# A change to a kernel

A Trainium2 kernel in raw Bass. Each change is traced through the code before it is run; then its result is given, and at the end why.

## The kernel

This version passes the check below. Parts that the changes do not touch are left out, as marked.

~~~python
from contextlib import ExitStack
import math
import numpy as np
import concourse.bass as bass
from concourse import mybir
ALU = mybir.AluOpType
ACT = mybir.ActivationFunctionType
AX = mybir.AxisListType
F32 = mybir.dt.float32
F16 = mybir.dt.float16
BF16 = mybir.dt.bfloat16
I32 = mybir.dt.int32
P = 128
# ... lines 14 to 20 left out
class Batch:
    def __init__(self, loop, offset, buffers, half=None, back=None):
        self.loop, self.offset, self.buffers, self.half, self.back = loop, offset, buffers, half, back
        self.rows = slice(0, 4) if half is None else slice(2 * half, 2 * half + 2)
        self.columns = slice(128 * self.rows.start, 128 * self.rows.stop)
        self.tiles = range(self.rows.start, self.rows.stop)
        self.last_part = 1 if half is None else half
        self.number = buffers * loop + offset
        self.slot = offset % buffers
        self.turn = loop + offset // buffers
        self.loads = self.number + (2 if buffers == 1 else 0)
        self.made = self.number + (1 if buffers == 1 else 0)
    def other(self, distance):
        return Batch(self.loop, self.offset + distance, self.buffers)
    @property
    def done(self):
# ... lines 37 to 43 stand in the diff
    **dict.fromkeys(("xT", "lat", "q", "k", "v", "q_split", "k_split"), "pre"),
# ... lines 45 to 51 stand in the diff
STEPS = 32
TENSOR_STEPS = {
    1: [("z", 0, 0), ("z", 1, 0), ("pv_end", 3, 0)], 3: [("xT", 0, 0), ("pv_end", 3, 1)], 5: [("xT", 1, 0), ("pv_end", 3, 2)],
# ... lines 55 to 66 stand in the diff
    8: [("heads_end", 3)], 10: [("lat", 0), ("q_split", 0), ("z_moments",)],
    15: [("x1_low", 0), ("x1_low", 1), ("k_split", 0), ("den_invert",), ("k_split", 1)], 17: [("v", 0)],
    18: [("heads", 0), ("act_scales",)], 20: [("v", 1), ("x_stats",), ("x_moments",), ("q_split", 1)], 25: [("heads", 1)],
    26: [("quantize",)], 27: [("y", 0)], 28: [("y", 1), ("y_stats",), ("y_moments",), ("heads", 2)],
# ... lines 71 to 89 stand in the diff
    ("x1_moments", 2, None), ("z_stats", 3, None), ("den_invert", 1, None), ("z_moments", 3, None), ("x1_low", 2, None, 0),
    ("x1_low", 2, None, 1), ("act_scales", 2, None), ("quantize", 2, None), ("y", 1, None, 0), ("y_stats", 1, 0), ("y_moments", 1, 0),
    ("y", 1, None, 1), ("y_stats", 1, 1), ("x1_make", 1, 0), ("y_moments", 1, 1), ("z", 2, None, 0), ("x1_stats", 1, 0),
    ("x1_moments", 1, 0), ("z", 2, None, 1), ("x1_make", 1, 1), ("x1_stats", 1, 1), ("x1_moments", 1, 1), ("z_stats", 2, None),
    ("z_moments", 2, None), ("x1_low", 1, 0, 0), ("x1_low", 1, 1, 1), ("act_scales", 1, 0), ("act_scales", 1, 1), ("quantize", 1, 0),
    ("quantize", 1, 1), ("z", 1, None, 0), ("z_stats", 1, 0), ("z_moments", 1, 0), ("z", 1, None, 1), ("z_stats", 1, 1),
    ("z_moments", 1, 1),
]
POOL_CLOSING = [
    ("x1_apply", 2, None), ("rstd4", 3, None), ("add_out", 3, None), ("heads_normalize", 1, 0), ("heads_normalize", 1, 1),
    ("rstd2", 1, 0), ("rstd2", 1, 1), ("x1_apply", 1, 0), ("x1_apply", 1, 1), ("rstd4", 2, None), ("add_out", 2, None), ("rstd4", 1, 0),
    ("rstd4", 1, 1), ("add_out", 1, 0), ("add_out", 1, 1),
# ... lines 102 to 108 stand in the diff
    table, age = {}, [0, 0, 0]
    for n, (stage, part, _) in enumerate(ORDER_ALL, 1):
        if (stage, part) in table:
            continue
        if stage in ("k", "v"):
# ... lines 114 to 117 left out
            table[stage, part] = age.index(min(age))
            age[table[stage, part]] = n
    return table
BANK = bank_table()
# ... lines 122 to 128 stand in the diff
CLOSING_BANKS = 7
CLOSING_BANK = closing_banks()
# ... lines 131 to 137 stand in the diff
OFF_UNITS = (
    ((0, RISE, 1, 3, 0), (1, FALL, 0, 1, 384)),
    ((1, RISE, 2, 2, 0), (2, FALL, 0, 2, 256)),
    ((2, RISE, 3, 1, 0), (3, FALL, 0, 3, 128)),
# ... lines 142 to 161 left out
):
    B, S, D = x.shape
    LAT = W_down.shape[1]
    H = 16
    HD = D // H
    DC = D // P
    T = S // P
# ... lines 169 to 178 left out
    with ExitStack() as ctx:
        def sb(name, shape, dt=F32):
            return ctx.enter_context(nc.sbuf_tensor(name, shape, dt))
        def sem(name):
# ... lines 183 to 185 left out
        misc_ps = ctx.enter_context(nc.psum_tensor("misc_ps", [P, 3, S], F32))
        def tokens(bank):
            return whole(bank).rearrange("p (t n) -> p t n", t=2)
        def whole(bank):
            return misc_ps[:, bank, :] if bank < 3 else scores_ps[:, bank - 3, :]
# ... lines 191 to 198 stand in the diff
            at = (tile - ver) * P
            return ver, slice(at, at + tiles * P)
        wq = sb("wq", [P, DC, D])
# ... lines 202 to 207 left out
        ident_bf = sb("ident_bf", [P, P], BF16)
# ... lines 209 to 215 left out
        zero = sb("zero", [P, 1])
# ... lines 217 to 221 left out
        xT = sb("xT", [P, DC, S])
# ... lines 223 to 245 left out
        q_int = x1_hl[:, 0].rearrange("p c n -> p (c n)").bitcast(BF16).rearrange("p (t n) -> p t n", t=T)
        q_intT = x1_hl[:, 1].rearrange("p c n -> p (c n)").bitcast(BF16).rearrange("p (c n) -> p c n", c=DC)
# ... lines 248 to 253 left out
                      var_eps=sb(f"ln{n}_var_eps", [P, T]), root=sb(f"ln{n}_root", [P, T]), rstd=sb(f"ln{n}_rstd", [P, T]),
                      neg_mean=sb(f"ln{n}_neg_mean", [P, T]), shift=sb(f"ln{n}_shift", [P, T]))
              for n in (1, 2, 3, 4)}
# ... lines 257 to 262 stand in the diff
        q_full, q_head = q_flat[:, 0:DC * S].rearrange("p (c n) -> p c n", c=DC), q_flat[:, DC * S:(DC + 1) * S]
        k_full, k_head = k_flat[:, 0:DC * S].rearrange("p (c n) -> p c n", c=DC), k_flat[:, DC * S:(DC + 1) * S]
        row_max = absmax
# ... lines 266 to 284 left out
        tern_o = weight_in(q_int)
# ... lines 286 to 298 left out
        first_loaded, second_loaded, rest_loaded, constants = map(sem, ("first_loaded", "second_loaded", "rest_loaded", "constants"))
        ffn_loaded = sem("ffn_loaded")
        setup_dve, setup_pe, setup_act = map(sem, ("setup_dve", "setup_pe", "setup_act"))
        x_loaded = sem("x_loaded")
        res_loaded, out_stored = sem("res_loaded"), sem("out_stored")
        ln_stats, ln_moments, ln_eps_added, ln_rstd, ln_ready = (
            {n: sem(f"ln{n}_{what}") for n in ln} for what in ("stats_done", "moments_done", "eps_added", "rstd_done", "ready"))
        in_psum = {s: sem(f"{s}_in_psum") for s in PARTS}
        taken = {s: sem(f"{s}_taken") for s in PARTS}
        def part_count(stage, b, part):
# ... lines 309 to 314 stand in the diff
            "z_var_scaled", "z_rstd", "z_shift", "square_ready", "ws_steps", "g_max_raw"))
        den_ready, heads_compacted = sem("den_ready"), sem("heads_compacted")
        q_stored, k_stored = [sem("q_stored0"), sem("q_stored1")], [sem("k_stored0"), sem("k_stored1")]
        rep_spread = [sem("rep_spread0"), sem("rep_spread1")]
        scores_ready, diag_decayed, off_probs, diag_probs, pv_done, heads_taken = map(sem, (
            "scores_ready", "diag_decayed", "off_probs", "diag_probs", "pv_done", "heads_taken"))
        den_gathered, den_inverted, den_returned, den_spread_done, heads_ready = map(sem, (
            "den_gathered", "den_inverted", "den_returned", "den_spread_done", "heads_ready"))
        g_copied, g_scored, g_clamped, g_decayed, g_max, g_probs, g_turned, g_probsT, g_pv, g_taken = map(sem, (
# ... lines 324 to 337 left out
        def run_pipeline(eng, iteration, enter_loop=None):
            def one(i):
                iteration(0, i, {group: 0 <= i + distance < B for group, distance in DISTANCE_OF.items()})
# ... lines 341 to 343 left out
            with eng.Fori(0, (B - 6) // 2) as loop:
# ... lines 345 to 348 left out
            for i in range(B - 2, B):
                one(i)
        def closing(back, half=None):
            return Batch(0, B - back, 2, half, back)
        @block.sync
        def _(sp):
# ... lines 355 to 369 left out
            for dst, src in first:
                sp.dma_start(dst, src).then_inc(first_loaded, 16)
            sp.wait_ge(first_loaded, 16 * FIRST)
            for dst, src in second:
                sp.dma_start(dst, src).then_inc(second_loaded, 16)
            for dst, src in rest:
                sp.dma_start(dst, src).then_inc(rest_loaded, 16)
            def gather_den(b, heads_done, opened=0):
                sp.wait_ge(heads_done, opened + count(HQ, b, HQ))
                for g in range(4):
                    row = W32 * g + HD
                    sp.dma_start(den_dram[0, :, g], heads[row:row + 1, :, :]).then_inc(den_gathered, 16)
            def pack_den(b):
                sp.wait_ge(den_gathered, count(64, b, 64))
                packed = den_dram[0].rearrange("a g (s c) -> (a g s) c", s=8)
                sp.dma_start(den_packed[:], packed).then_inc(den_ready, 16)
            def compact(b, half, heads_done, opened=0):
                sp.wait_ge(heads_done, opened + count(HQ, b, 2 * (half + 1)))
                for g in range(4):
                    row = 64 * half + HD * g
                    sp.dma_start(heads_c[row:row + HD], heads[W32 * g:W32 * g + HD, 2 * half:2 * half + 2, :])\
                        .then_inc(heads_compacted, 16)
            def return_den(b):
                sp.wait_ge(den_inverted, b.number + 1)
                packed = den_dram[1].rearrange("a g (s c) -> (a g s) c", s=8)
                sp.dma_start(packed, den_inv[:]).then_inc(den_returned, 16)
            def spread_den(b):
                sp.wait_ge(den_returned, count(16, b, 16))
                for half in range(2):
                    for g in range(4):
                        row = 64 * half + HD * g
                        src = den_dram[1, 2 * half:2 * half + 2, g].unsqueeze(0).to_broadcast([HD, 2, S])
                        sp.dma_start(den_spread[row:row + HD], src).then_inc(den_spread_done, 16)
# ... lines 403 to 408 stand in the diff
            def store_k(b, c):
                sp.wait_ge(split_done, count(len(SPLITS), b, SPLITS.index(("k", c)) + 1))
                sp.dma_start(k_dram[c], k_hl[:, c]).then_inc(k_stored[c], 16)
            def spread(b, c):
                scored = STEPS * (c + 1) // 2
                if not (isinstance(b.number, int) and b.number == 0):
                    sp.wait_ge(scores_ready, count(STEPS, b.other(-1), scored))
                sp.wait_ge(q_stored[c], 16 * (b.number + 1))
# ... lines 417 to 419 left out
                for again in range(2):
                    sp.dma_start(q_rep[again:P:2, mine].rearrange("p a v n -> p a (v n)"), q_rows).then_inc(rep_spread[c], 16)
                sp.wait_ge(k_stored[c], 16 * (b.number + 1))
# ... lines 423 to 429 stand in the diff
                b = Batch(loop, offset, 2)
                for group, step, *part in SYNC_STEPS:
                    if present[group]:
                        if step == "compact" and part[0] == 0 and present["a"]:
                            sp.wait_ge(in_psum["y"], part_count("y", b.other(-1), 1))
                        steps[step](b.other(DISTANCE_OF[group]), *part)
            def opening_batch(b):
                store_q(b, 0)
                store_k(b, 0)
                spread(b, 0)
                store_k(b, 1)
                store_q(b, 1)
            opening_batch(Batch(0, 0, 2))
            def fast_path():
                run_pipeline(sp, iteration)
                for step, back, half, *part in SYNC_CLOSING:
                    steps[step](closing(back, half), *part)
                sp.wait_ge(out_stored, OPEN + 16 * (B + 1))
            def general_path():
                for c in range(DC):
                    sp.wait_ge(q_stored[c], 16)
                    sp.wait_ge(k_stored[c], 16)
                with sp.Fori(0, B) as i:
                    b = Batch(i, 0, 1)
                    gather_den(b, g_taken, OPEN)
                    compact(b, 0, g_taken, OPEN)
                    compact(b, 1, g_taken, OPEN)
# ... lines 457 to 462 stand in the diff
        @block.tensor
        def _(pe):
            mm = nc.tensor.matmul
            holder = [None] * CLOSING_BANKS
            def await_taken(stage, part, b):
                opened = OPEN if stage == "z" else 0
                if not (isinstance(b.number, int) and b.number < 0):
                    pe.wait_ge(taken[stage], opened + part_count(stage, b, part))
            def claim(stage, part, b, bank=None):
                bank = bank_of(stage, part, b) if bank is None else bank
                if holder[bank] is not None and holder[bank] != (stage, part, b):
                    await_taken(*holder[bank])
                holder[bank] = (stage, part, b)
                return bank
            def xT_stage(b, part, piece):
                pe.wait_ge(xn_ready, b.loads + 1)
                bank = claim("xT", part, b)
                for t in range(T):
                    ins = nc.tensor.transpose(misc_ps[:, bank, t * P:(t + 1) * P], xn[:, t, part * P:(part + 1) * P], ident[:])
                ins.then_inc(in_psum["xT"], 1)
            def lat_stage(b, part, piece):
                bank = claim("lat", part, b)
                pe.wait_ge(taken["xT"], part_count("xT", b, 1))
                for c in range(DC):
                    for half in range(2):
                        ins = mm(misc_ps[LAT * half:LAT * (half + 1), bank, 0:S // 2], w_lat[:, c, :],
                                 xT[:, c, half * S // 2:(half + 1) * S // 2], start=(c == 0), stop=(c == DC - 1))
                ins.then_inc(in_psum["lat"], 1)
            def q_stage(b, part, piece):
                if piece == 0:
                    claim("q", part, b)
                    pe.wait_ge(taken["xT"], part_count("xT", b, 1))
                ins = mm(misc_ps[:, BANK["q", part], :], wq[:, piece, part * P:(part + 1) * P], xT[:, piece, :],
                         start=(piece == 0), stop=(piece == DC - 1))
                if piece == DC - 1:
                    ins.then_inc(in_psum["q"], 1)
            def k_stage(b, part, piece):
                bank = claim("k", part, b)
                claim("k", part, b, bank + 1)
                pe.wait_ge(taken["lat"], part_count("lat", b, 0))
                for half in range(2):
                    rows = slice(LAT * half, LAT * (half + 1))
                    ins = mm(misc_ps[:, bank + half, (1 - half) * S // 2:(2 - half) * S // 2], w_up_k[rows, part * P:(part + 1) * P],
                             latT[rows, :], start=True, stop=True)
                ins.then_inc(in_psum["k"], 1)
            def v_stage(b, part, piece):
                bank = claim("v", 0, b)
                claim("v", 1, b, bank + 1)
                pe.wait_ge(taken["lat"], part_count("lat", b, 0))
                for n in range(2):
                    for half in range(2):
                        rows = slice(LAT * half, LAT * (half + 1))
                        ins = mm(tokens(bank + half)[:, n, :], latT[rows, n * P:(n + 1) * P], w_up_v[rows, :], start=True, stop=True)
                        if n == 1:
                            ins.then_inc(in_psum["v"], 1)
            def y_stage(b, part, piece):
                if piece == 0:
                    pe.wait_ge(heads_ready, b.done)
                    claim("y", part, b)
                t = 2 * part + piece
                for c in range(DC):
                    ins = mm(tokens(bank_of("y", part, b))[:, piece, :], heads_c[:, c, t * P:(t + 1) * P], wo[:, c, :],
                             start=(c == 0), stop=(c == DC - 1))
                if piece == 1:
                    ins.then_inc(in_psum["y"], 1)
            def x1T_stage(b, part, piece):
                pe.wait_ge(x1n_ready, b.done)
                bank = claim("x1T", part, b)
                if b.half is not None:
                    for t in b.tiles:
                        for c in range(DC):
                            ins = nc.tensor.transpose(tokens(bank)[:, c, (t % 2) * P:(t % 2 + 1) * P], x1n[:, t, c * P:(c + 1) * P], ident[:])
                    ins.then_inc(in_psum["x1T"], 1)
                    return
                for t in range(T):
                    ins = nc.tensor.transpose(whole(bank)[:, t * P:(t + 1) * P], x1n[:, t, part * P:(part + 1) * P], ident[:])
                ins.then_inc(in_psum["x1T"], 1)
            def xh_stage(b, part, piece):
                bank = claim("xh", part, b)
                pe.wait_ge(taken["x1T"], part_count("x1T", b, b.last_part))
                for n in range(2):
                    t = 2 * part + n
                    for c in range(DC):
                        for hl in range(2):
# ... lines 547 to 562 stand in the diff
                        ins = mm(tokens(bank)[:, n, :], q_intT[:, c, t * P:(t + 1) * P], ternary[:, c, :],
                                 start=(c == 0), stop=(c == DC - 1))
                ins.then_inc(in_psum["z"], 1)
            def emptied(b, h):
# ... lines 567 to 571 left out
            def scores(b, h, first):
# ... lines 573 to 582 left out
                for kt, kv, qv, qt, n, at in blocks:
                    for par in range(2):
                        rows = slice(64 * par, 64 * par + 64)
                        kv_, k_cols = columns(kv, kt)
                        qv_, q_cols = columns(qv, qt, n)
                        ins = mm(scores_ps[:, place + par, at:at + n * P], k_rep[rows, pair, kv_, k_cols],
                                 q_rep[rows, pair, qv_, q_cols], start=True, stop=True)
                ins.then_inc(scores_ready, 1)
            def pv(b, quad, kt):
                if kt == 0:
                    pe.wait_ge(diag_probs, count(HQ, b, quad + 1))
                    if quad == 0:
                        pe.wait_ge(taken["v"], part_count("v", b, 1))
                    if not (isinstance(b.number, int) and b.number == 0 and quad == 0):
                        pe.wait_ge(heads_taken, count(HQ, b, quad))
                for g in range(4):
                    at = (4 * quad + g) * VDIM
                    ins = mm(heads_ps[W32 * g:W32 * (g + 1), :], v_sb[:, b.slot, kt, at:at + W32],
# ... lines 601 to 607 stand in the diff
                for h in range(STEPS):
                    if own:
                        if h == 0:
                            pe.wait_ge(rep_spread[0], 16 * SPREADS * (b.number + 1))
                        if h == STEPS // 2:
                            pe.wait_ge(rep_spread[1], 16 * SPREADS * (b.number + 1))
                        scores(b, h, not post_a)
                    for stage, part, piece in TENSOR_STEPS.get(h, []):
                        if present[GROUP[stage]]:
                            stages[stage](b.other(DISTANCE[stage]), part, piece)
            def enter_loop(loop, b):
                for held in holder[:3]:
                    await_taken(*held)
                for stage, part, _ in ORDER_ALL:
                    before = b.other(DISTANCE[stage] - 1)
                    holder[BANK[stage, part]] = (stage, part, before)
                    if stage == "k":
                        holder[BANK[stage, part] + 1] = (stage, part, before)
                    if stage == "v":
                        holder[BANK[stage, part] + 1] = (stage, 1, before)
# ... lines 628 to 654 left out
            def turn_ternary():
                pe.wait_ge(rest_loaded, 16 * REST)
                pe.wait_ge(setup_dve, 3)
                for oc in range(DC):
                    for ic in range(DC):
                        nc.tensor.transpose(scores_ps[:, 0, :].bitcast(BF16).rearrange("p (c n) -> p c n", c=DC)[:, ic, oc * P:(oc + 1) * P],
                                            tern_o[:, oc, ic * P:(ic + 1) * P], ident_bf[:])
# ... lines 662 to 664 left out
            def opening_batch(b):
# ... lines 666 to 670 left out
                for piece in range(2):
                    q_stage(b, 0, piece)
# ... lines 673 to 680 left out
                for piece in range(2):
                    q_stage(b, 1, piece)
# ... lines 683 to 685 left out
            def fast_path():
                run_pipeline(pe, iteration, enter_loop)
                for stage, back, half, part, piece in TENSOR_CLOSING:
                    stages[stage](closing(back, half), part, piece)
            def general_path():
                for stage, parts in PARTS.items():
                    if GROUP[stage] == "pre":
                        pe.wait_ge(taken[stage], parts)
                with pe.Fori(0, B) as i:
                    b = Batch(i, 0, 1)
                    pe.wait_ge(taken["z"], OPEN + 2 * b.number)
                    holder[:] = [None] * CLOSING_BANKS
                    for stage, part, piece in GENERAL_ORDER["before"]:
                        stages[stage](b, part, piece)
# ... lines 700 to 720 left out
                    for stage, part, piece in GENERAL_ORDER["after"]:
                        stages[stage](b, part, piece)
            both_paths(pe, fast_path, general_path)
        @block.scalar
        def _(act):
            def x1T_take(b, part):
                act.wait_ge(in_psum["x1T"], part_count("x1T", b, part))
                if b.half is not None:
                    nc.scalar.activation(x1_hl[:, 0, :, b.columns], tokens(bank_of("x1T", part, b)), ACT.Copy).then_inc(x1_high, 1)
                    return
                nc.scalar.activation(x1_hl[:, 0, part, :], whole(bank_of("x1T", part, b)), ACT.Copy).then_inc(x1_high, 1)
            def load_x(b, part):
                if not (isinstance(b.number, int) and b.number == 0):
                    act.wait_ge(xn_ready, b.number)
                nc.scalar.dma_start(x_in[:], x_tok[b.number]).then_inc(x_loaded, 16)
            def load_res(b, part):
                if not (isinstance(b.number, int) and b.number == 0):
                    act.wait_ge(x1_ready, b.number)
                nc.scalar.dma_start(x_res[:], x_tok[b.number]).then_inc(res_loaded, 16)
            def round_x(b, t):
                if t == b.rows.start:
                    act.wait_ge(inv_ready, b.done)
                    if b.buffers == 2 and not (isinstance(b.number, int) and b.number == 0):
                        act.wait_ge(ffn_normed, b.number)
                ins = nc.scalar.activation(ffn[:, t, :], tokens(bank_of("xh", t // 2, b))[:, t % 2, :], ACT.Identity, bias=magic[:],
# ... lines 746 to 755 stand in the diff
                act.wait_ge(scores_ready, count(STEPS, b, h + 1))
                if two == 0 and unit == 1 and not (first and quad < 2):
                    act.wait_ge(pv_done, count(SLOTS, b, T * (quad - 1)))
# ... lines 759 to 767 left out
            def iteration(loop, offset, present):
                b = Batch(loop, offset, 2)
                own, post_a = present["own"], present["a"]
                for h in range(STEPS):
                    for stage, part in SCALAR_STEPS.get(h, []):
                        if present[GROUP[stage]]:
                            takes[stage](b.other(DISTANCE[stage]), part)
                    if own and h % 4:
                        off_exp(b, h, not post_a)
                    if own and h % 8 == 7:
                        diag_exp(b, h // 8)
            def opening_batch(b):
                load_x(b, 0)
# ... lines 781 to 785 left out
                load_x(b.other(1), 0)
# ... lines 787 to 791 left out
            def fast_path():
                run_pipeline(act, iteration)
                for stage, back, half, part in SCALAR_CLOSING:
                    takes[stage](closing(back, half), part)
            def general_path():
                with act.Fori(0, B) as i:
                    b = Batch(i, 0, 1)
                    act.wait_ge(out_stored, OPEN + 16 * b.number)
                    act.wait_ge(rep_spread[0], 16 * SPREADS)
                    act.wait_ge(xn_ready, b.loads)
                    nc.scalar.dma_start(x_in[:], x_tok[b.number]).then_inc(x_loaded, 16)
                    nc.scalar.dma_start(x_res[:], x_tok[b.number]).then_inc(res_loaded, 16)
                    for stage, part, piece in GENERAL_ORDER["before"]:
                        if piece == 0 and stage == "q":
                            act.wait_ge(in_psum["q"], part_count("q", b, part))
                            nc.scalar.activation(q_full[:, part, :], misc_ps[:, BANK["q", part], :], ACT.Copy, scale=1.0 / 16)\
                                .then_inc(taken["q"], 1)
                        elif piece == 0 and stage == "k":
                            act.wait_ge(in_psum["k"], part_count("k", b, part))
                            nc.scalar.activation(k_full[:, part, :], k_tokens(part), ACT.Copy).then_inc(taken["k"], 1)
                    with act.Fori(0, HQ) as a:
                        quad = HQ * i + a
                        for g in range(4):
                            head = 4 * quad + g
                            act.wait_ge(g_max, head + 1)
                            for t in range(T):
                                ins = nc.scalar.activation(gen_probs[:, t, :], raw[:, t, :], ACT.Exp,
                                                           bias=neg_max[:, t:t + 1], scale=16 * K_GAIN)
# ... lines 820 to 826 stand in the diff
        @block.gpsimd
        def _(pool):
            pool.wait_ge(constants, 1)
            def rstd(n, b):
                m = ln[n]
                done = b.loads + 1 if n == 1 else b.done
                rows, width = b.rows, b.rows.stop - b.rows.start
                mean, var = m["moments"][:, rows, 0], m["moments"][:, rows, 1]
                pool.wait_ge(ln_moments[n], done)
                nc.gpsimd.tensor_tensor(m["neg_mean"][:, rows], zero[:].to_broadcast([P, width]), mean, ALU.subtract)
                if n == 4:
                    nc.gpsimd.tensor_tensor(m["var"][:, rows], var, xscale_sq[:, rows], ALU.mult).then_inc(z_var_scaled, 1)
                    pool.wait_ge(z_var_scaled, done)
                nc.gpsimd.tensor_tensor(m["var_eps"][:, rows], m["var"][:, rows] if n == 4 else var, eps[:, rows], ALU.add).then_inc(ln_eps_added[n], 1)
                pool.wait_ge(ln_eps_added[n], done)
                root = (m["root"] if n == 4 else m["rstd"])[:, rows]
                nc.gpsimd.tensor_tensor(root, m["var_eps"][:, rows], minus_half[:, rows], ALU.pow).then_inc(ln_rstd[n], 1)
                pool.wait_ge(ln_rstd[n], done)
                if n == 1 and not (isinstance(b.number, int) and b.number == 0):
                    pool.wait_ge(taken["xT"], part_count("xT", b.other(-1), 1))
                if n == 4:
                    nc.gpsimd.tensor_tensor(m["rstd"][:, rows], root, xscale[:, rows], ALU.mult).then_inc(z_rstd, 1)
                    pool.wait_ge(z_rstd, done)
                    nc.gpsimd.tensor_tensor(m["var_eps"][:, rows], m["neg_mean"][:, rows], m["rstd"][:, rows], ALU.mult).then_inc(z_shift, 1)
                    pool.wait_ge(z_shift, done)
                    nc.gpsimd.tensor_tensor(m["shift"][:, rows], m["var_eps"][:, rows], y_shift[:, b.slot, rows], ALU.add).then_inc(ln_ready[n], 1)
                else:
                    shift = y_shift[:, b.slot, rows] if n == 2 else m["shift"][:, rows]
                    nc.gpsimd.tensor_tensor(shift, m["neg_mean"][:, rows], m["rstd"][:, rows], ALU.mult).then_inc(ln_ready[n], 1)
# ... lines 856 to 862 left out
            def x1_apply(b):
                m = ln[3]
                rstd(3, b)
                for t in b.tiles:
# ... lines 867 to 875 left out
            def heads_normalize(b):
                pool.wait_ge(heads_compacted, count(128, b, 128))
                pool.wait_ge(den_spread_done, count(128, b, 128))
                nc.gpsimd.tensor_tensor(heads_c[:, :, b.columns], heads_c[:, :, b.columns], den_spread[:, :, b.columns], ALU.mult).then_inc(heads_ready, 1)
            def add_out(b):
                m = ln[4]
                pool.wait_ge(ln_ready[4], b.done)
                if not (isinstance(b.number, int) and b.number == 0):
                    pool.wait_ge(out_stored, OPEN + count(16, b, 0))
                nc.gpsimd.tensor_tensor(gate[:], zero[:], zero[:], ALU.add)
                for t in b.tiles:
# ... lines 887 to 889 left out
                pool.wait_ge(ffn_normed, b.done)
                nc.gpsimd.tensor_tensor(out_sb[:, b.rows], out_sb[:, b.rows], x1[:, b.slot, b.rows], ALU.add).then_inc(out_ready, 1)
            steps = {"rstd2": lambda b: rstd(2, b), "rstd4": lambda b: rstd(4, b), "heads_normalize": heads_normalize, "add_out": add_out,
                     "x_apply": x_apply, "x1_apply": x1_apply}
            def iteration(loop, offset, present):
                b = Batch(loop, offset, 2)
                for step in POOL_STEPS:
                    if isinstance(step, tuple):
                        if present["pre"]:
                            split(b.other(1), *step)
                    elif present[GROUP[step]]:
                        steps[step](b.other(DISTANCE[step]))
# ... lines 902 to 908 left out
            def fast_path():
                run_pipeline(pool, iteration)
                for step, back, half in POOL_CLOSING:
                    steps[step](closing(back, half))
            def general_path():
                with pool.Fori(0, B) as i:
                    b = Batch(i, 0, 1)
                    for step in ("x_apply", "heads_normalize", "rstd2", "x1_apply", "rstd4", "add_out"):
                        steps[step](b)
            both_paths(pool, fast_path, general_path)
        @block.vector
        def _(dve):
# ... lines 921 to 925 left out
            v.memset(zero[:], 0.0)
            v.memset(eps[:], EPS).then_inc(constants, 1)
            for n, opened in enumerate((out_stored, taken["z"], g_pv, g_taken)):
# ... lines 929 to 934 left out
            def ln_moments_of(n, b):
                dve.wait_ge(ln_stats[n], b.loads + 1 if n == 1 else b.done)
# ... lines 937 to 945 left out
            def xT_take(b, part):
                dve.wait_ge(in_psum["xT"], part_count("xT", b, part))
                v.tensor_copy(xT[:, part, :], misc_ps[:, BANK["xT", part], :]).then_inc(taken["xT"], 1)
            def lat_take(b, part):
                dve.wait_ge(in_psum["lat"], part_count("lat", b, 0))
                v.tensor_copy(latT[:], misc_ps[:, BANK["lat", part], 0:S // 2]).then_inc(taken["lat"], 1)
            def v_take(b, part):
                dve.wait_ge(in_psum["v"], part_count("v", b, part))
# ... lines 954 to 957 left out
                ins.then_inc(taken["v"], 1)
            def y_take(b, part):
                dve.wait_ge(in_psum["y"], part_count("y", b, part))
                v.tensor_copy(y_sb[:, 2 * part:2 * part + 2, :], tokens(bank_of("y", part, b))).then_inc(taken["y"], 1)
# ... lines 962 to 967 left out
            def weigh(b, name, part):
                at = SPLITS.index((name, part))
                dve.wait_ge(in_psum[name], part_count(name, b, part))
                if not (isinstance(b.number, int) and b.number == 0 and at < 2):
                    dve.wait_ge(split_done, count(len(SPLITS), b, at - 1))
                bank = misc_ps[:, BANK["q", part], :] if name == "q" else k_tokens(part)
# ... lines 974 to 977 left out
                ins.then_inc(taken[name], 1)
                dve.wait_ge(taken[name], part_count(name, b, part))
                if not (isinstance(b.number, int) and b.number == 0):
                    dve.wait_ge(rep_spread[part], 16 * SPREADS * b.number)
# ... lines 982 to 986 left out
            def y_stats(b):
                dve.wait_ge(taken["y"], part_count("y", b, b.last_part))
# ... lines 989 to 991 left out
            def x1_make(b):
                dve.wait_ge(ln_ready[2], b.done)
                dve.wait_ge(res_loaded, count(16, b, 16))
                if b.buffers == 2 and not (isinstance(b.number, int) and b.number < 2):
                    dve.wait_ge(out_ready, b.number - 1)
# ... lines 997 to 1000 left out
            def x1_stats(b):
                dve.wait_ge(x1_ready, b.done)
# ... lines 1003 to 1005 left out
            def x1_low(b, part):
                dve.wait_ge(x1_high, part_count("x1T", b, part))
                if b.half is not None:
                    v.tensor_tensor(x1_hl[:, 1, :, b.columns], tokens(bank_of("x1T", part, b)), x1_hl[:, 0, :, b.columns], ALU.subtract)\
                        .then_inc(taken["x1T"], 1)
                    return
                v.tensor_tensor(x1_hl[:, 1, part, :], whole(bank_of("x1T", part, b)), x1_hl[:, 0, part, :], ALU.subtract)\
                    .then_inc(taken["x1T"], 1)
            def act_scales(b):
                for part in range(2) if b.half is None else (b.half,):
                    dve.wait_ge(in_psum["xh"], part_count("xh", b, part))
                    ins = v.tensor_reduce(absmax[:, 2 * part:2 * part + 2], tokens(bank_of("xh", part, b)), AX.X, ALU.max,
                                          apply_absolute_value=True)
                ins.then_inc(absmax_ready, 1)
                dve.wait_ge(absmax_ready, b.done)
                if not (isinstance(b.number, int) and b.number == 0):
                    dve.wait_ge(ln_ready[4], b.number)
                v.tensor_scalar(xscale[:, b.rows], absmax[:, b.rows], 1.0 / QMAX, float(np.float32(SCALE_FLOOR) * np.float32(1.0 / QMAX)), ALU.mult, ALU.max)\
                    .then_inc(xscale_ready, 1)
                dve.wait_ge(xscale_ready, b.done)
                v.reciprocal(xscale_inv[:, b.rows], xscale[:, b.rows]).then_inc(inv_ready, 1)
                v.tensor_tensor(xscale_sq[:, b.rows], xscale[:, b.rows], xscale[:, b.rows], ALU.mult).then_inc(square_ready, 1)
            def quantize(b):
                dve.wait_ge(taken["xh"], part_count("xh", b, b.last_part))
                v.tensor_scalar(q_int[:, b.rows], ffn[:, b.rows], MAGIC, QMAX, ALU.subtract, ALU.min).then_inc(qint_ready, 1)
            def z_take(b, part):
                dve.wait_ge(in_psum["z"], part_count("z", b, part))
                v.tensor_tensor(ffn[:, 2 * part:2 * part + 2, :], tokens(bank_of("z", part, b)), wscale_rows[:].unsqueeze(1).to_broadcast([P, 2, D]),
                                ALU.mult).then_inc(taken["z"], 1)
            def z_stats(b):
                dve.wait_ge(taken["z"], OPEN + part_count("z", b, b.last_part))
# ... lines 1037 to 1039 left out
            steps = {"x_stats": x_stats, "x_moments": x_moments, "xT": xT_take, "lat": lat_take, "v": v_take, "y": y_take,
# ... lines 1041 to 1052 left out
            def iteration(loop, offset, present):
                b = Batch(loop, offset, 2)
                own, post_a = present["own"], present["a"]
# ... lines 1056 to 1142 left out
            def general_path():
                with dve.Fori(0, B) as i:
# ... lines 1145 to 1152 left out
                    with dve.Fori(0, HQ) as a:
                        quad = HQ * i + a
                        chunk = a // 2
                        dve.wait_ge(taken["v"], part_count("v", b, 1))
# ... lines 1157 to 1230 left out
~~~

## The check

Each version is built for the chip and then run in the instruction-level simulator with its race detector on. The run must end, and the outputs must be finite and agree with the reference within bounds. A version can fail by a data race, a semaphore race, a deadlock, NaN or inf, wrong values, a read of memory that it has not written, or a refusal by the build. The simulator fills memory that was never written with NaN and refuses most reads of bytes that still belong to an earlier tile.

## Change 1, to the kernel above

~~~diff
--- before.py
+++ after.py
@@ -37,7 +37,7 @@
         return self.number + 2 if self.half == 1 else self.number + 1
 def count(per_batch, batch, done):
     return per_batch * batch.number + done
-PARTS = {"xT": 2, "x1T": 2, "lat": 1, "xh": 2, "q": 2, "k": 2, "qintT": 1, "y": 2, "z": 2, "v": 2}
+PARTS = {"xT": 2, "x1T": 2, "lat": 1, "xh": 2, "q": 2, "k": 2, "y": 2, "z": 2, "v": 2}
 DISTANCE_OF = {"load": 2, "pre": 1, "own": 0, "a": -1, "b": -2, "c": -3}
 GROUP = {
     **dict.fromkeys(("load_x", "x_stats", "x_moments", "x_apply"), "load"),
@@ -45,7 +45,7 @@
     **dict.fromkeys(("heads", "pv"), "own"),
     **dict.fromkeys(("pv_end", "heads_end", "load_res", "den_invert", "heads_normalize", "y", "y_stats", "y_moments", "rstd2"), "a"),
     **dict.fromkeys(("x1_make", "x1_stats", "x1_moments", "rstd3", "x1_apply", "x1T", "x1_low", "xh", "act_scales",
-                     "round_x", "quantize", "qintT"), "b"),
+                     "round_x", "quantize", "turn_q"), "b"),
     **dict.fromkeys(("z", "z_stats", "z_moments", "rstd4", "add_out"), "c"),
 }
 DISTANCE = {stage: DISTANCE_OF[group] for stage, group in GROUP.items()}
@@ -55,12 +55,12 @@
     7: [("pv_end", 3, 3), ("lat", 0, 0)], 9: [("q", 0, 0), ("q", 0, 1)], 11: [("pv", 0, 0), ("x1T", 0, 0)],
     13: [("x1T", 1, 0), ("pv", 0, 1)], 15: [("k", 0, 0), ("pv", 0, 2), ("k", 1, 0), ("pv", 0, 3)], 17: [("v", 0, 0), ("xh", 0, 0)],
     19: [("xh", 1, 0), ("pv", 1, 0)], 21: [("pv", 1, 1), ("pv", 1, 2)], 23: [("q", 1, 0), ("q", 1, 1), ("pv", 1, 3)],
-    25: [("y", 0, 0), ("y", 0, 1)], 27: [("pv", 2, 0), ("qintT", 0, 0)], 29: [("y", 1, 0), ("y", 1, 1)],
+    25: [("y", 0, 0), ("y", 0, 1)], 27: [("pv", 2, 0)], 29: [("y", 1, 0), ("y", 1, 1)],
     31: [("pv", 2, 1), ("pv", 2, 2), ("pv", 2, 3)],
 }
 SCALAR_STEPS = {
     4: [("load_res", 0)], 12: [("x1T", 0)], 14: [("x1T", 1)], 15: [("load_x", 0)], 21: [("round_x", 0)],
-    22: [("round_x", 1), ("round_x", 2), ("round_x", 3)], 30: [("qintT", 0)],
+    22: [("round_x", 1), ("round_x", 2), ("round_x", 3)],
 }
 VECTOR_STEPS = {
     1: [("z", 0), ("z", 1), ("x1_make",)], 2: [("xT", 0)], 5: [("x1_stats",), ("xT", 1), ("x1_moments",), ("z_stats",)],
@@ -71,19 +71,19 @@
 }
 POOL_STEPS = ["x1_apply", ("q", 0), "rstd4", "add_out", ("k", 0), "heads_normalize", ("k", 1), "x_apply", ("q", 1), "rstd2"]
 SYNC_STEPS = [("own", "spread", 1), ("a", "gather_den"), ("a", "pack_den"), ("pre", "store_q", 0), ("a", "compact", 1),
-              ("a", "return_den"), ("a", "spread_den"), ("pre", "store_k", 0), ("pre", "spread", 0), ("own", "compact", 0),
+              ("a", "return_den"), ("a", "spread_den"), ("pre", "store_k", 0), ("pre", "spread", 0), ("b", "turn_q"), ("own", "compact", 0),
               ("pre", "store_q", 1), ("pre", "store_k", 1), ("c", "store_out")]
 TENSOR_CLOSING = [
     ("z", 3, None, 0, 0), ("pv_end", 1, None, 3, 0), ("pv_end", 1, None, 3, 1), ("pv_end", 1, None, 3, 2), ("pv_end", 1, None, 3, 3),
     ("z", 3, None, 1, 0), ("x1T", 2, None, 0, 0), ("x1T", 2, None, 1, 0), ("xh", 2, None, 0, 0), ("xh", 2, None, 1, 0),
-    ("y", 1, 0, 0, 0), ("y", 1, 0, 0, 1), ("y", 1, 1, 1, 0), ("y", 1, 1, 1, 1), ("qintT", 2, None, 0, 0), ("z", 2, None, 0, 0),
-    ("z", 2, None, 1, 0), ("x1T", 1, 0, 0, 0), ("x1T", 1, 1, 1, 0), ("xh", 1, 0, 0, 0), ("xh", 1, 1, 1, 0), ("qintT", 1, 0, 0, 0),
-    ("z", 1, 0, 0, 0), ("qintT", 1, 1, 0, 0), ("z", 1, 1, 1, 0),
+    ("y", 1, 0, 0, 0), ("y", 1, 0, 0, 1), ("y", 1, 1, 1, 0), ("y", 1, 1, 1, 1), ("z", 2, None, 0, 0),
+    ("z", 2, None, 1, 0), ("x1T", 1, 0, 0, 0), ("x1T", 1, 1, 1, 0), ("xh", 1, 0, 0, 0), ("xh", 1, 1, 1, 0),
+    ("z", 1, 0, 0, 0), ("z", 1, 1, 1, 0),
 ]
 SCALAR_CLOSING = [
     ("x1T", 2, None, 0), ("load_res", 1, None, 0), ("x1T", 2, None, 1), ("round_x", 2, None, 0), ("round_x", 2, None, 1),
-    ("round_x", 2, None, 2), ("round_x", 2, None, 3), ("qintT", 2, None, 0), ("x1T", 1, 0, 0), ("x1T", 1, 1, 1), ("round_x", 1, 0, 0),
-    ("round_x", 1, 0, 1), ("round_x", 1, 1, 2), ("round_x", 1, 1, 3), ("qintT", 1, 0, 0), ("qintT", 1, 1, 0),
+    ("round_x", 2, None, 2), ("round_x", 2, None, 3), ("x1T", 1, 0, 0), ("x1T", 1, 1, 1), ("round_x", 1, 0, 0),
+    ("round_x", 1, 0, 1), ("round_x", 1, 1, 2), ("round_x", 1, 1, 3),
 ]
 VECTOR_CLOSING = [
     ("z", 3, None, 0), ("heads_end", 1, None, 3), ("x1_make", 2, None), ("z", 3, None, 1), ("x1_stats", 2, None),
@@ -102,7 +102,7 @@
 ]
 SYNC_CLOSING = [
     ("gather_den", 1, None), ("pack_den", 1, None), ("return_den", 1, None), ("compact", 1, None, 1), ("spread_den", 1, None),
-    ("store_out", 3, None), ("store_out", 2, None), ("store_out", 1, 0), ("store_out", 1, 1),
+    ("store_out", 3, None), ("turn_q", 2, None), ("turn_q", 1, 0), ("turn_q", 1, 1), ("store_out", 2, None), ("store_out", 1, 0), ("store_out", 1, 1),
 ]
 ORDER_ALL = [step for h in sorted(TENSOR_STEPS) for step in TENSOR_STEPS[h] if step[0] in PARTS]
 def bank_table():
@@ -122,7 +122,7 @@
 def closing_banks():
     table = {}
     for stage, back, half, part, _ in TENSOR_CLOSING:
-        key = stage, (half or 0) if stage == "qintT" else part, back
+        key = stage, part, back
         if stage in PARTS and key not in table:
             table[key] = len(table) % CLOSING_BANKS
     return table
@@ -131,7 +131,7 @@
 def bank_of(stage, part, b):
     return BANK[stage, part] if b.back is None else CLOSING_BANK[stage, part, b.back]
 GENERAL_ORDER = {when: [step for name in names for step in ORDER_ALL if step[0] == name]
-                 for when, names in (("before", ("xT", "lat", "q", "k", "v")), ("after", ("y", "x1T", "xh", "qintT", "z")))}
+                 for when, names in (("before", ("xT", "lat", "q", "k", "v")), ("after", ("y", "x1T", "xh", "z")))}
 RATE = 0.01 * 0.01
 RISE, FALL = 0, 1
 EDGE = 384
@@ -191,8 +191,6 @@
         def k_tokens(part):
             at = BANK["k", part] * S + S // 2
             return misc_ps[:].rearrange("p a n -> p (a n)")[:, at:at + S]
-        def turned_bf16(bank):
-            return whole(bank).bitcast(BF16).rearrange("p (c n) -> p c n", c=DC)
         def decay_of(tile):
             return decay[:, (T - 1 - tile) * P:(T - 1 - tile) * P + S]
         def columns(ver, tile, tiles=1):
@@ -257,6 +255,7 @@
         q_dram = nc.dram_tensor("q_scratch", [DC, P, 2, SPAN], F16, kind="Internal").ap()
         k_dram = nc.dram_tensor("k_scratch", [DC, P, 2, SPAN], F16, kind="Internal").ap()
         den_dram = nc.dram_tensor("den_scratch", [2, 4, HQ, S], F32, kind="Internal").ap()
+        gate_dram = nc.dram_tensor("gate_scratch", [B + 1, 1, 1], F32, kind="Internal").ap()
         SPREADS = 6
         q_flat = q_rep[:].rearrange("p a v n -> p (a v n)").bitcast(F32)
         k_flat = k_rep[:].rearrange("p a v n -> p (a v n)").bitcast(F32)
@@ -309,6 +308,7 @@
             return PARTS[stage] * (b.made if GROUP[stage] == "pre" else b.number) + part + 1
         xn_ready, high_done, split_done, x1_high, x1_ready, x1n_ready = map(sem, (
             "xn_ready", "high_done", "split_done", "x1_high", "x1_ready", "x1n_ready"))
+        q_turned, gated = map(sem, ("q_turned", "gated"))
         absmax_ready, xscale_ready, inv_ready, qint_ready, ffn_normed, out_ready = map(sem, (
             "absmax_ready", "xscale_ready", "inv_ready", "qint_ready", "ffn_normed", "out_ready"))
         z_var_scaled, z_rstd, z_shift, square_ready, ws_steps, g_max_raw = map(sem, (
@@ -403,6 +403,14 @@
             def store_out(b):
                 sp.wait_ge(out_ready, b.done)
                 sp.dma_start(out_tok[b.number][:, b.rows], out_sb[:, b.rows]).then_inc(out_stored, 16)
+            def turn_q(b):
+                if b.half == 1:
+                    sp.wait_ge(q_turned, 16 * T * DC * b.number + 16 * DC * b.rows.start)
+                sp.wait_ge(qint_ready, b.done)
+                sp.dma_start(gate_dram[b.done - 1], zero[0:1, :]).then_inc(gated, 16)
+                for t in b.tiles:
+                    for c in range(DC):
+                        sp.dma_start_transpose(q_intT[:, c, t * P:(t + 1) * P], q_int[:, t, c * P:(c + 1) * P]).then_inc(q_turned, 16)
             def store_q(b, c):
                 sp.wait_ge(split_done, count(len(SPLITS), b, SPLITS.index(("q", c)) + 1))
                 sp.dma_start(q_dram[c], q_hl[:, c]).then_inc(q_stored[c], 16)
@@ -423,7 +431,7 @@
                 for again in range(2):
                     for hl in range(2):
                         sp.dma_start(k_rep[2 * again + hl:P:4, mine].rearrange("p a v n -> p a (v n)"), k_rows[hl]).then_inc(rep_spread[c], 16)
-            steps = {"spread": spread, "store_q": store_q, "store_k": store_k, "store_out": store_out, "pack_den": pack_den,
+            steps = {"spread": spread, "store_q": store_q, "store_k": store_k, "store_out": store_out, "turn_q": turn_q, "pack_den": pack_den,
                      "return_den": return_den, "spread_den": spread_den,
                      "gather_den": lambda b: gather_den(b, heads_taken), "compact": lambda b, half: compact(b, half, heads_taken)}
             def iteration(loop, offset, present):
@@ -457,6 +465,7 @@
                     pack_den(b)
                     return_den(b)
                     spread_den(b)
+                    turn_q(b)
                     store_out(b)
                 sp.wait_ge(out_stored, OPEN + 16 * B)
             both_paths(sp, fast_path, general_path)
@@ -547,16 +556,9 @@
                             ins = mm(tokens(bank)[:, n, :], x1_hl[:, hl, c, t * P:(t + 1) * P], hadamard[:, c, :],
                                      start=(c == 0 and hl == 0), stop=(c == DC - 1 and hl == 1))
                 ins.then_inc(in_psum["xh"], 1)
-            def qintT_stage(b, part, piece):
-                pe.wait_ge(qint_ready, b.done)
-                bank = claim("qintT", b.half or 0, b)
-                for t in b.tiles:
-                    for c in range(DC):
-                        ins = nc.tensor.transpose(turned_bf16(bank)[:, c, t * P:(t + 1) * P], q_int[:, t, c * P:(c + 1) * P], ident_bf[:])
-                ins.then_inc(in_psum["qintT"], 1)
             def z_stage(b, part, piece):
                 bank = claim("z", part, b)
-                pe.wait_ge(taken["qintT"], part_count("qintT", b, b.half or 0))
+                pe.wait_ge(q_turned, 16 * T * DC * b.number + 16 * DC * b.rows.stop)
                 for n in range(2):
                     t = 2 * part + n
                     for c in range(DC):
@@ -601,7 +603,7 @@
                              probs[:, quad % 2, g, kt, :], start=(kt == 0), stop=(kt == T - 1))
                 ins.then_inc(pv_done, 1)
             stages = {"xT": xT_stage, "lat": lat_stage, "q": q_stage, "k": k_stage, "v": v_stage, "y": y_stage,
-                      "x1T": x1T_stage, "xh": xh_stage, "qintT": qintT_stage, "z": z_stage, "pv": pv, "pv_end": pv}
+                      "x1T": x1T_stage, "xh": xh_stage, "z": z_stage, "pv": pv, "pv_end": pv}
             def iteration(loop, offset, present):
                 b = Batch(loop, offset, 2)
                 own, post_a = present["own"], present["a"]
@@ -746,10 +748,7 @@
                                            scale=xscale_inv[:, t:t + 1])
                 if t % 2:
                     ins.then_inc(taken["xh"], 1)
-            def qintT_take(b, part):
-                act.wait_ge(in_psum["qintT"], part_count("qintT", b, b.half or 0))
-                nc.scalar.activation(q_intT[:, :, b.columns], turned_bf16(bank_of("qintT", b.half or 0, b))[:, :, b.columns], ACT.Copy).then_inc(taken["qintT"], 1)
-            takes = {"round_x": round_x, "qintT": qintT_take, "x1T": x1T_take, "load_x": load_x, "load_res": load_res}
+            takes = {"round_x": round_x, "x1T": x1T_take, "load_x": load_x, "load_res": load_res}
             def off_exp(b, h, first):
                 pair, unit = divmod(h, 4)
                 quad, two = divmod(pair, 2)
@@ -820,7 +819,7 @@
                             ins.then_inc(g_probs, 1)
                         act.wait_ge(g_pv, OPEN + 4 * quad + 4)
                         nc.scalar.activation(heads[:, a, :], heads_ps[:], ACT.Copy).then_inc(g_taken, 1)
-                    for step, parts in (("x1T", 2), ("round_x", T), ("qintT", 1)):
+                    for step, parts in (("x1T", 2), ("round_x", T)):
                         for part in range(parts):
                             takes[step](b, part)
             both_paths(act, fast_path, general_path)
~~~

### Trace

1. The diff, hunk by hunk.
 - `PARTS` loses "qintT", so `in_psum["qintT"]` and `taken["qintT"]` go. `GROUP` gains "turn_q" in group b.
 - `TENSOR_STEPS` loses qintT at step 27. `SCALAR_STEPS` loses it at step 30.
 - `SYNC_STEPS` gains `("b", "turn_q")` before own compact 0. The PE and ACT closing lists lose qintT.
 - `SYNC_CLOSING` gains turn_q 2, 1/0 and 1/1 before `store_out` 2. The key in `closing_banks` becomes plain.
 - `GENERAL_ORDER` loses qintT, and `turned_bf16` goes.
 - New: `gate_dram` [B+1,1,1], semaphores `q_turned` and `gated`, and `turn_q`, which issues up to 8 DMA transposes from `q_int` into `q_intT`.
 - `z_stage` waits on `q_turned`. `qintT_stage` and `qintT_take` are removed. The general SP path calls `turn_q`.

2. Operands of the new DMA. `q_int[:, t, c*P:(c+1)*P]` is [128,128] bf16 in SBUF, and its destination `q_intT[:, c, t*P:(t+1)*P]` is also [128,128] bf16 in SBUF. The Trainium skill, "DMA: Bandwidth & Descriptors", wants HWDGE, a 2-byte dtype, partitions in multiples of 16, a 32-byte aligned SBUF destination and no accumulate. SP is HWDGE, there are 128 partitions, and the column offsets step by 256 bytes. Orientation: source partition is token and column is feature, so the destination partition is feature and column is token. `z_stage` reads `q_intT[:, c, t*P:...]` as the stationary operand in that layout. The values match the removed PE transposes.

3. The same page warns that two transposing streams in flight corrupt each other. All printed transposing DMAs come from SP, and ACT issues only plain loads. There is one stream.

4. The gate. `gate_dram[b.done - 1]` takes index n for batch n, B-1 for the last batch's half 0, and B for its half 1 (`done` = number+2). B+1 rows cover this and no row is written twice on a path. Its source `zero[0:1, :]` comes from a DVE memset. `qint_ready` is incremented by a much later DVE instruction, so the bytes are written first. `gated` has no waiter and nobody reads the row, so it orders nothing that is needed.

5. Does the DMA write `q_intT` while xh matmuls still read `x1_hl[:, 1]`? `turn_q` waits `qint_ready >= b.done`. `quantize` waits `taken["xh"]`, which `round_x` increments after `inv_ready`; that follows `act_scales`, which waits `in_psum["xh"]` for both parts. The xh matmuls have ended. For the last batch, `quantize` 1/0 stands after `act_scales` 1/1 on DVE, so half 1's xh reads are over too, and half 0 may overwrite columns 0..255 of both chunks.

6. Does batch k+1 overwrite `q_int` while a DMA still reads it? ACT `x1T_take` writes `x1_hl[:, 0]` after `in_psum["x1T"]`. On PE, z for k runs at step 1 of iteration k+3, and x1T for k+1 at step 11 of the same iteration. z waits `q_turned >= 128k + 32*4 = 128(k+1)`. With k=0 that is 128, all eight DMAs at 16 each. The reads are over before x1T starts. `x1_low(k+1)` writes `x1_hl[:, 1]` after `x1_high`, hence after PE finished z of k. In closing, z 2 precedes x1T 1 on PE. Half 1's `quantize` writes tiles 2 and 3 while half 0's DMAs read tiles 0 and 1, which are disjoint.

7. Can `q_turned` reach a threshold through the wrong DMAs? Full batches: `turn_q` of k+1 needs `quantize` of k+1, which needs x1T of k+1, which PE issues after its wait for 128(k+1). No increments overlap. Last batch, n=B-1: half 0 ends at 128n+64, and z 1/0 waits 128n + 32*2, the same value. Half 1 could fill that count, but `turn_q` first waits `16*T*DC*b.number + 16*DC*b.rows.start` = 128n+64. That line closes it. Half 1 ends at 128n+128, the threshold for `rows.stop`=4.

8. Deadlock in the steady loop. SP stops in `turn_q` until DVE step 26. Before it SP has issued spread 1 of own, gather, pack, compact 1, return, spread_den, store_q 0, store_k 0 and spread 0. DVE up to 26 needs `q_split` 1, which waits `rep_spread[1]` for the own batch, the first SP step. Later SP steps are compact 0, store_q 1, store_k 1 and `store_out` of c; compact 0 already waited `in_psum["y"]` part 1 from PE step 29. `heads_normalize` of the a batch needs its compact 0, issued the iteration before, and compact 1, issued above. No printed wait leading to `quantize` needs a later SP step.

9. Deadlock in closing. `turn_q` 1/0 and 1/1 now precede `store_out` 2. Does `quantize` of B-1 need that store? Its `round_x` waits `ffn_normed >= B-1`, from `add_out` 2, which waits `out_stored` at OPEN+16(B-2); that is `store_out` 3, issued earlier. `act_scales` 1 waits `ln_ready[4] >= B-1` from rstd4 2, which needs z 2 and so `turn_q` 2, already issued. `x1_make` 1 waits `out_ready >= B-2`, from `add_out` 3. Only `add_out` 1 needs `store_out` 2, and it comes after these quantizations. The order closes without a cycle.

10. PSUM banks. In `bank_table` the entries before step 27 are unchanged; only y part 1 moves, to the oldest bank, last held by xh 1, taken by `round_x` at ACT step 22, before PE step 29. `claim` awaits the holder and `enter_loop` recomputes the holders from `BANK`. Closing: z3 0,1; x1T2 2,3; xh2 4,5; y 6,0; z2 1,2; x1T1 3,4; xh1 5,6; z1 0,1. First use of banks 3 to 6 is as before, and every reuse waits the earlier holder's take. For instance, z2 part 1 in bank 2 waits `taken["x1T"]`, incremented after both ACT and DVE have read.

11. Waits lost on ACT and PE. ACT lost its wait on `in_psum["qintT"]`; its next `ffn` write waits `ffn_normed`, which follows z and so `quantize`. PE lost its `qint_ready` wait, replaced by `q_turned`. In the general path ACT waits `out_stored` for the previous batch, SP runs `turn_q` after `spread_den` and before `store_out`, and z waits 128(i+1). Lines 700 to 720 are left out and are not relied on.

12. The riskiest new access is the DMA reading `q_int` and writing `q_intT` over the aliased `x1_hl`. It is closed by `qint_ready` before and by the `q_turned` wait in `z_stage` after; the half-batch count is closed by the wait at the head of `turn_q`. Remaining doubt is the builder's handling of the transposes, for which step 2 found no broken rule. The forecast is a pass.

Verdict before the run: it passes the check (chance of passing: 80 in 100).

### Result

The version failed with a semaphore race.

~~~text
SemaphoreRace: The program ends on core 0 but no engine of the core is ordered after these semaphore increments. Wait for each on core 0 before the program ends (a plain Pool drain also waits for Pool's own DMAs):
  semaphore $156 gated: SP (I-228) (incremented it to 16), SP (I-293) (incremented it to 32), SP (I-409) (incremented it to 48), 29 more, and last SP (I-715) (incremented it to 528)
~~~

## Trying a fix

The message names `gated` alone, raised on SP and never waited for before the end. The change adds its one increment: `sp.dma_start(gate_dram[b.done - 1], zero[0:1, :]).then_inc(gated, 16)` in `turn_q`. Step 4 noticed the missing waiter but judged only data order; completion of those DMAs must be observed too. The list is cut by "29 more": three shown, 29 and the last make 33 increments, and 33 * 16 = 528. That fits the fast path, one gate per batch and two for the halved last, B + 1 in all. The wait on `out_stored` covers other DMAs. A repair must wait for the full count on each path: 16 * (B + 1) fast, 16 * B general. The two ends of SP's paths suffice, since nobody reads the rows. `q_turned` already has its final wait in `z_stage`.

~~~diff
--- before.py
+++ after.py
@@ -454,4 +454,5 @@
                     steps[step](closing(back, half), *part)
                 sp.wait_ge(out_stored, OPEN + 16 * (B + 1))
+                sp.wait_ge(gated, 16 * (B + 1))
             def general_path():
                 for c in range(DC):
@@ -469,4 +470,5 @@
                     store_out(b)
                 sp.wait_ge(out_stored, OPEN + 16 * B)
+                sp.wait_ge(gated, 16 * B)
             both_paths(sp, fast_path, general_path)
         @block.tensor
~~~

Each new wait asks for exactly the total its path adds, so SP ends only after every gate DMA has landed, and no increment is left uncounted. No gate depends on anything after these waits, so they cannot deadlock. A wrong count would hang, but 528 in the message confirms the fast path's. The run reached its end, which speaks against an earlier race or deadlock; the remaining risk is wrong values from the transposes, checked afterwards. Chance of passing: 88 in 100.

The patched version passed the check.

The pass confirms that the unwaited `gated` increments were the reported fault and that no second one showed, though the patched version was not run on a chip. It cures the fault, and the new waits stand only at the ends of SP's two paths. "A wrong count would hang" holds only for a count too high; one too low would leave increments unawaited. The try said that 528 confirms the fast path's count. `B` is not printed, so 528 only fits that path if `B` is 32; the pass bears out the wait on the path that ran. The message and the pass do not prove the general path's wait, which rests on the one `turn_q(b)` in each turn of its loop.

## Why change 1 failed

Some engine must be ordered after each DMA's semaphore increment before the program ends. The rule comes from the message. SP's old final wait covers `out_stored`, and completing a store here does not prove a gate DMA's increment of `gated`. Before the change there was no gate DMA, and qintT used PE and ACT, whose increments had waiters. Nothing printed reads `gate_dram`, so the outputs do not depend on the gate; harm on a chip is unclear.

The trace in hindsight. Step 4 failed. It recorded that "`gated` has no waiter" and then closed with "it orders nothing that is needed". That tests only whether data depends on the gate. It assumed that an increment nobody needs may go unawaited.

The printed code hinted otherwise: `fast_path` and `general_path` on SP both end with waits for the whole `out_stored` total, including the final stores, which no later stage consumes. The check lists a semaphore race among its failures, without defining it. Step 12 then looked only at `q_int` and `q_intT`.

The recounts of `q_turned` in steps 6 and 7 and the closing banks in step 10 hold. The patched version leaves them as they were.

To carry over. When a change adds a DMA's semaphore increments, see that on each path some engine is ordered after every one of them before the program ends, even if nothing reads the data written. A wait for the semaphore's full final count does this.
